# Cross-attention layer with top-6 routing and a 64-expert feed-forward block

A Trainium2 kernel in raw Bass, and a series of changes to it. Each change is traced through the code, then its result is given.

The kernel runs in two phases, attention with routing over four batches and then the experts, which pass rows through the DRAM tensors `x2_rows` and `table`. The expert phase runs 16 rounds of six steps: four experts and two halves of a shared expert, on five sets of 128 gathered rows. Weights arrive in four raw slots, are split into a high part by the scalar engine and a low part by the vector engine in three counted pieces, and feed three-product matmuls. The Pool engine gathers rows into `xg` and adds the results from `eo` into the output by indirect DMA. Each engine has its own program, pipelined a few steps ahead in places, and within a phase only semaphore counts such as `weights_split`, `eo_ready` and `rows_added` order them.

## The inputs

The reference program's inputs, by name, type and shape:

~~~text
x: float32 [4, 512, 512]
ctx_2048: float32 [4, 512, 512]
mask_BxSx4224_bf0: bool [4, 512, 1056]
L0_xattn_wq: float32 [512, 512]
L0_xattn_wk: float32 [512, 512]
L0_xattn_wv: float32 [512, 512]
L0_xattn_wo: float32 [512, 512]
L0_ffn_gate_w: float32 [64, 512]
L0_ffn_gate_up_proj: float32 [64, 512, 384]
L0_ffn_down_proj: float32 [64, 192, 512]
L0_ffn_shared_gate_w: float32 [384, 512]
L0_ffn_shared_up_w: float32 [384, 512]
L0_ffn_shared_down_w: float32 [512, 384]
~~~

## The kernel

This version passes the check below. Parts that the changes do not touch are left out, as marked.

~~~python
from contextlib import ExitStack
import numpy as np
import concourse.bass as bass
from concourse import mybir
F32 = mybir.dt.float32
F32R = mybir.dt.float32r
BF16 = mybir.dt.bfloat16
I32 = mybir.dt.int32
U32 = mybir.dt.uint32
ALU = mybir.AluOpType
ACT = mybir.ActivationFunctionType
AX = mybir.AxisListType
P = 128
B, S, D = 4, 512, 512
T = B * S
C = D // P
NT = S // P
KV = 2 * S
E, K, CAP = 64, 6, 128
I = 192
SI = 2 * I
EPS = 1e-5
SCALE = float(D) ** -0.5
ROWS = T + CAP
OVER = float(1 << 20)
BANKS = 4
FIRST = [("xnT", i) for i in range(NT)] + [("q", m) for m in range(C)] + [("k", m) for m in range(C)]
def groups_of(more):
    nxt = more * 1
    return (
        [("v", 0), ("v", 1), ("pT", 0), ("pT", 1), ("v", 2), ("pT", 2), ("pT", 3), ("v", 3)]
        + [("pT", n) for n in range(4, 2 * NT)]
        + [("xnT", 0), ("xnT", 1)] * nxt + [("av", m) for m in range(C)]
        + [("xnT", 2), ("xnT", 3)] * nxt + [("wo", i) for i in range(NT)]
        + [("q", 0), ("q", 1)] * nxt + [("x2T", i) for i in range(NT)] + [("q", 2), ("q", 3)] * nxt
        + [("logitsT", 0)] + [("k", 0)] * nxt + [("logits", 0)]
        + [("k", 1), ("k", 2), ("k", 3)] * nxt + [("pos", 0), ("pos", 1)]
    )
GROUPS = {"first": FIRST, True: groups_of(True), False: groups_of(False)}
PER = len(GROUPS[True])
assert PER % BANKS == 0 and len(FIRST) % BANKS == 0
AT = {key: {name: n for n, name in enumerate(groups)} for key, groups in GROUPS.items()}
SPLIT = {key: [g for g in groups if g[0] in ("xnT", "q", "k", "v", "pT", "av", "x2T")]
         for key, groups in GROUPS.items()}
SPLIT_AT = {key: {name: n for n, name in enumerate(groups)} for key, groups in SPLIT.items()}
FIRST_ITEMS = ["gate", "wq'", "wk'", "ctxT'", "wv'"]
ITEMS = ["ctx", "wo", "ctxT'", "wq'", "wk'", "wv'"]
WSLOT = {"wq'": 0, "wk'": 1, "wv'": 0, "wo": 1}
def place(b, key, group):
    return AT[key][group] if key == "first" else len(FIRST) + b * PER + AT[key][group]
def split_place(b, key, group):
    if key == "first":
        return SPLIT_AT[key][group]
    return len(SPLIT["first"]) + b * len(SPLIT[True]) + SPLIT_AT[key][group]
def item_place(b, key, name):
    return FIRST_ITEMS.index(name) if key == "first" else len(FIRST_ITEMS) + b * len(ITEMS) + ITEMS.index(name)
def wait_alone(eng, sem, value, passed):
    eng.wait_ge(sem, value)
    eng.sem_inc(passed, 1)
def attention_and_router(nc, ctx, t, table, x2_rows):
    def sb(name, shape, dt=F32):
        return ctx.enter_context(nc.sbuf_tensor(name, shape, dt))
    def sem(name):
        return ctx.enter_context(nc.semaphore(name))
    def pair(name, shape):
        return sb(name + "_hi", shape, F32R), sb(name + "_lo", shape, F32R)
# ... lines 67 to 118 left out
    bank = ctx.enter_context(nc.psum_tensor("bank", [P, BANKS, 512], F32))
    scores = ctx.enter_context(nc.psum_tensor("scores", [P, 2, KV], F32))
# ... lines 121 to 156 left out
    def flat(operand):
        return tuple(h[:, :, :].rearrange("p c n -> p (c n)") for h in operand)
    def weight(name):
        return tuple(h[:, WSLOT[name], :].rearrange("p (c n) -> p c n", n=D) for h in w)
    def item_dest(name):
        if name in WSLOT:
            return tuple(h[:, WSLOT[name], :] for h in w)
        return flat({"ctxT'": ctxT, "ctx": cx, "gate": gate}[name])
    def item_stage(b, key, name):
        parity = (FIRST_ITEMS.index(name) if key == "first"
                  else len(FIRST_ITEMS) + ITEMS.index(name)) % 2
        return stage[:, parity, 0:(C * E if name == "gate" else C * D)]
    def split_dest(group):
        kind, n = group
        if kind in ("xnT", "x2T"):
            return tuple(h[:, :, n * P:(n + 1) * P] for h in (xnT if kind == "xnT" else x2T))
        if kind == "pT":
            i, c = n // 2, (n % 2) * 4
            return tuple(h[:, c:c + 4, i * P:(i + 1) * P] for h in pT)
        to = {"q": qT, "k": kT, "v": v, "av": qT}[kind]
        return tuple(h[:, n:n + 1, :] for h in to)
    def bank_of(key, group):
        return bank[:, AT[key][group] % BANKS, :]
    def split_source(key, group):
        inner = P if group[0] in ("xnT", "x2T", "pT") else 512
        return bank_of(key, group).rearrange("p (c n) -> p c n", n=inner)
    @block.sync
    def _(sp):
        def load_item(b, key, name, source_batch=None):
            n = item_place(b, key, name)
            sp.wait_ge(item_low, n + 1)
            dst = item_stage(b, key, name)
            if name == "gate":
                src = t["gateT"]
            elif name == "ctxT'":
                src = t["ctxT"][source_batch]
            elif name == "ctx":
                dst = dst.rearrange("p (c n) -> p c n", n=D)
                src = ctx_v[source_batch]
            else:
                src = weight_source[name]
            parity = (FIRST_ITEMS.index(name) if key == "first"
                      else len(FIRST_ITEMS) + ITEMS.index(name)) % 2
            sp.dma_start(dst, src).then_inc(stage_loaded[parity], 16)
        def body(b, more):
            load_item(b, more, "ctx", b)
            load_item(b, more, "wo")
            if more:
                sp.wait_ge(group_taken, b * PER + len(FIRST) + BANKS)
                sp.dma_start(xn[:, :, :], x_v[b + 1]).then_inc(x_loaded, 16)
            sp.wait_ge(base_stored, b * 16 * NT + 16 * NT)
            sp.dma_start(res[:, :, :], x_v[b]).then_inc(res_loaded, 16)
            if more:
                for name in ("ctxT'", "wq'", "wk'"):
                    load_item(b, more, name, b + 1)
            for i in range(NT):
                sp.wait_ge(base_ready, b * NT + i + 1)
                sp.dma_start(out_v[b, i], res[:, i, :]).then_inc(base_stored, 16)
                sp.wait_ge(x2_ready, b * NT + i + 1)
                sp.dma_start(x2_v[b, i], x2[:, i, :]).then_inc(x2_stored, 16)
            if more:
                load_item(b, more, "wv'")
        sp.nop().then_inc(base_stored, 16 * NT)
        sp.dma_start(xn[:, :, :], x_v[0]).then_inc(x_loaded, 16)
        sp.wait_ge(const_ready, 1)
        for name in FIRST_ITEMS:
            load_item(0, "first", name, 0)
        pad_rows = pbuf[:, 0, 0:2 * E]
        zero_rows = pbuf[:, 1, 0:D]
        sp.dma_start(table.rearrange("(s e) b -> s (e b)", s=CAP), pad_rows).then_inc(pads_stored, 16)
        sp.dma_start(x2_rows[T:ROWS, :], zero_rows).then_inc(pads_stored, 16)
        sp.dma_start(t["out"][T:ROWS, :], zero_rows).then_inc(pads_stored, 16)
        with sp.Fori(0, B - 1) as b:
            body(b, True)
        body(B - 1, False)
        sp.wait_ge(base_stored, 16 * NT * (B + 1))
        sp.wait_ge(x2_stored, 16 * NT * B)
        sp.wait_ge(pads_stored, 48)
    @block.gpsimd
    def _(pool):
        steps = [0]
        def link(ins):
            steps[0] += 1
            ins.then_inc(pool_step, 1)
            pool.wait_ge(pool_step, steps[0])
# ... lines 242 to 262 left out
        def body(b, more):
# ... lines 264 to 266 left out
            for i in range(NT):
                pool.wait_ge(var_ready, b * (NT + 1) + 1 + (1 if more else 0) + i + 1)
                pool.tensor_tensor(rstd2[:, i:i + 1], veps2[:, i:i + 1], half[:, 0:1],
                                   ALU.pow).then_inc(rstd_ready, 1)
            wait_alone(pool, rows_ready, b + 1, passed)
            for i in range(NT):
                for k in range(K):
                    pool.indirect_dma_start(
                        out=table, out_offset=bass.IndirectOffsetOnAxis(ap=slot[:, i, k:k + 1], axis=0),
                        in_=rows[:, i, k, :], in_offset=None, bounds_check=E * CAP - 1,
                        oob_is_err=False).then_inc(scattered, 16)
# ... lines 278 to 287 left out
    def _(act):
        def high_item(b, key, name):
            n = (FIRST_ITEMS.index(name) if key == "first" else len(FIRST_ITEMS) + ITEMS.index(name))
            loads = n // 2 + 1 if key == "first" else b * (len(ITEMS) // 2) + n // 2 + 1
            act.wait_ge(stage_loaded[n % 2], loads * 16)
            act.activation(item_dest(name)[0], item_stage(b, key, name), ACT.Copy).then_inc(item_high, 1)
        def after(b, key, group):
            act.wait_ge(group_full, place(b, key, group) + 1)
        def high(b, key, group):
            after(b, key, group)
            act.activation(split_dest(group)[0], split_source(key, group), ACT.Copy).then_inc(high_done, 1)
        def body(b, more):
            def exp(i):
                act.wait_ge(negmax_ready, b * NT + i + 1)
                if i >= 2:
                    after(b, more, ("pT", 2 * (i - 2) + 1))
                act.activation(pbuf[:, i % 2, :], scores[:, i % 2, :], ACT.Exp,
                               bias=negmax[:, i:i + 1], scale=SCALE,
                               accum_out=rowsum[:, i:i + 1]).then_inc(exp_done, 1)
            def h(*groups):
                for group in groups:
                    high(b, more, group)
# ... lines 310 to 335 left out
            for i in range(NT):
# ... lines 337 to 341 left out
                act.activation(e8[:, i, :], top8[:, i, :], ACT.Exp,
                               bias=negtop[:, i:i + 1]).then_inc(router_exp, 1)
                if more and i < 3:
                    h(("k", i + 1))
            act.wait_ge(x2_stored, (b + 1) * 16 * NT)
# ... lines 347 to 361 left out
    def _(dve):
        LINKS = 54
# ... lines 364 to 366 left out
        def link(ins, alone=False):
            step[0] += 1
            ins.then_inc(vec_step, 1)
            if batch[0] is None:
                first[0] = step[0]
                dve.wait_ge(vec_step, step[0])
            elif alone:
                wait_alone(dve, vec_step, batch[0] * LINKS + first[0] + step[0], passed)
            else:
                dve.wait_ge(vec_step, batch[0] * LINKS + first[0] + step[0])
        def low_item(b, key, name):
            dve.wait_ge(item_high, item_place(b, key, name) + 1)
            hi, lo = item_dest(name)
            dve.tensor_tensor(lo, item_stage(b, key, name), hi.bitcast(F32),
                              ALU.subtract).then_inc(item_low, 1)
        def low(b, key, group):
            dve.wait_ge(high_done, split_place(b, key, group) + 1)
            hi, lo = split_dest(group)
            dve.tensor_tensor(lo, split_source(key, group), hi.bitcast(F32),
                              ALU.subtract).then_inc(group_taken, 1)
        def layernorm_stats():
            for i in range(NT):
                last = dve.bn_stats(stats[:, i, :], xn[:, i, :])
            link(last, alone=True)
            for i in range(NT):
                last = dve.bn_aggr(mv[:, i, :], stats[:, i, :])
            link(last)
            dve.tensor_scalar(veps[:, :], mv[:, :, 1], EPS, None, ALU.add).then_inc(var_ready, 1)
        def layernorm_apply():
            for i in range(NT):
                dve.tensor_scalar(xn[:, i, :], xn[:, i, :], mv[:, i, 0:1], rstd[:, i:i + 1],
                                  ALU.subtract, ALU.mult).then_inc(xn_ready, 1)
        def body(b, more):
            step[0] = 0
            batch[0] = b
            def after(group):
                dve.wait_ge(group_full, place(b, more, group) + 1)
            def l(*groups):
                for group in groups:
                    low(b, more, group)
            def maximum(i):
                dve.wait_ge(scores_full, b * NT + i + 1)
                link(dve.reduce_max(mx[:, i:i + 1], scores[:, i % 2, :], AX.X))
                dve.tensor_scalar(negmax[:, i:i + 1], mx[:, i:i + 1], -SCALE, None,
                                  ALU.mult).then_inc(negmax_ready, 1)
            def second_norm(i):
                dve.wait_ge(rstd_ready, b * (NT + 1) + 1 + (1 if more else 0) + i + 1)
                dve.tensor_scalar(x2[:, i, :], res[:, i, :], mv2[:, i, 0:1], rstd2[:, i:i + 1],
                                  ALU.subtract, ALU.mult).then_inc(x2_ready, 1)
            l(("v", 0))
            low_item(b, more, "ctx")
# ... lines 418 to 473 left out
            for i in range(NT):
# ... lines 475 to 486 left out
                dve.nop().then_inc(chosen_ready, 1)
                if more and i < 3:
                    l(("k", i + 1))
            for i in range(NT):
                after(("pos", i // 2))
                for k in range(K):
                    last = dve.scalar_tensor_tensor(
                        out=hot[:, k, :], in0=iota_e[:, :], scalar=argf[:, i, k:k + 1],
                        in1=bank_of(more, ("pos", i // 2))[:, (i % 2) * E:(i % 2 + 1) * E],
                        op0=ALU.is_equal, op1=ALU.mult, accum_out=posk[:, i, k:k + 1])
                link(last)
                if i % 2:
                    dve.nop().then_inc(group_taken, 1)
# ... lines 500 to 505 left out
            dve.wait_ge(slots_free, b + 1)
            dve.tensor_copy(slot[:, :, :], slotf[:, :, :])
            dve.tensor_copy(rows[:, :, :, 0], tok[:, :].unsqueeze(2).to_broadcast([P, NT, K]))
            link(dve.tensor_tensor(rows[:, :, :, 1], e8[:, :, 0:K],
# ... lines 510 to 512 left out
            link(dve.tensor_scalar(tok[:, :], tok[:, :], float(S), None, ALU.add))
            assert step[0] == (LINKS if more else LINKS - 2), step[0]
        dve.nop().then_inc(group_taken, BANKS)
        dve.nop().then_inc(item_low, 2)
# ... lines 517 to 536 left out
    def _(pe):
        def cols(n, width=P):
            return slice(n * width, (n + 1) * width)
        ALL = slice(None)
        def project(b, key, *groups):
            for group in groups:
                kind, m = group
                wt = weight("w" + kind + "'")
                claim(b, key, group)
                if kind == "v":
                    terms = [(at(xnT, ALL, c, cols(m)), at(wt, ALL, c, ALL)) for c in range(C)]
                else:
                    terms = [(at(wt, ALL, c, cols(m)), at(xnT, ALL, c, ALL)) for c in range(C)]
                chain(key, group, terms)
        def at(operand, *index):
            return tuple(h[index] for h in operand)
        def claim(b, key, group):
            pe.wait_ge(group_taken, place(b, key, group) + 1)
        def taken(b, key, group):
            pe.wait_ge(group_taken, place(b, key, group) + 1 + BANKS)
        def item(b, key, name):
            pe.wait_ge(item_low, item_place(b, key, name) + 1 + 2)
        def chain(key, group, terms):
            for n, (still, moving) in enumerate(terms):
                last = product(pe, bank_of(key, group), still, moving, n == 0, n == len(terms) - 1)
            last.then_inc(group_full, 1)
        def transposes(b, key, group, source):
            claim(b, key, group)
            for j in range(4):
                last = pe.transpose(bank_of(key, group)[:, cols(j)], source[:, cols(j)], ident[:, :])
            last.then_inc(group_full, 1)
        def body(b, more):
            def scores_of(i):
                if i >= 2:
                    pe.wait_ge(exp_done, b * NT + i - 1)
                for half_, keys in ((0, ctxT), (1, kT)):
                    for c in range(C):
                        last = product(pe, scores[:, i % 2, cols(half_, S)], at(qT, ALL, c, cols(i)),
                                       at(keys, ALL, c, ALL), c == 0, c == C - 1)
                last.then_inc(scores_full, 1)
            def pT_of(i):
                pe.wait_ge(exp_done, b * NT + i + 1)
                for n in (2 * i, 2 * i + 1):
                    transposes(b, more, ("pT", n), pbuf[:, i % 2, cols(n % 2, 512)])
            def next_xnT(*tiles):
                for i in tiles:
                    pe.wait_ge(xn_ready, (b + 1) * NT + i + 1)
                    transposes(b, more, ("xnT", i), xn[:, i, :])
            pe.wait_ge(item_low, b * len(ITEMS) + len(FIRST_ITEMS) + 2)
            project(b, more, ("v", 0))
            pe.wait_ge(group_taken, b * PER + len(FIRST) + BANKS)
            scores_of(0)
            scores_of(1)
# ... lines 590 to 602 left out
            for m in range(C):
                claim(b, more, ("av", m))
                chain(more, ("av", m), [(at(cx if c < C else v, ALL, c % C, cols(m)), at(pT, ALL, c, ALL))
                                        for c in range(2 * C)])
            if more:
# ... lines 608 to 625 left out
            for c in range(C):
                last = product(pe, bank_of(more, ("logitsT", 0))[0:E, :], at(gate, ALL, c, ALL),
                               at(x2T, ALL, c, ALL), c == 0, c == C - 1)
            last.then_inc(group_full, 1)
            if more:
                item(b, more, "wk'")
# ... lines 632 to 636 left out
            for i in range(NT):
# ... lines 638 to 641 left out
                pe.matmul(pos, before[:, :], chosen_b[:, i, :], start=True, stop=False)
                last = pe.matmul(pos, ones[:, :], earlier[:, i, :], start=False, stop=True)
                if i % 2:
                    last.then_inc(group_full, 1)
        pe.wait_ge(const_ready, 2)
        for i in range(NT):
# ... lines 648 to 656 left out
        body(B - 1, False)
def product(pe, out, still, moving, first, last):
    pe.matmul(out, still[0], moving[0], start=first, stop=False)
    pe.matmul(out, still[0], moving[1], start=False, stop=False)
    return pe.matmul(out, still[1], moving[0], start=False, stop=last)
def experts(nc, ctx, t, table, x2_rows):
    def sb(name, shape, dt=F32):
        return ctx.enter_context(nc.sbuf_tensor(name, shape, dt))
    def sem(name):
        return ctx.enter_context(nc.semaphore(name))
    def pair(name, shape):
        return sb(name + "_hi", shape, F32R), sb(name + "_lo", shape, F32R)
    U = 4
    SETS, STEPS = U + 1, U + 2
    ROUNDS = E // U
    assert ROUNDS == T // P
    GU = C * 2 * I
    HP = 2 * P
    RAW = 4
    PIECES = 3
    XGT = (0, 1, 0, 1, 2)
    gu_raw = sb("gu_raw", [P, RAW, GU])
    dn_raw = sb("dn_raw", [P, RAW, 2 * D])
    gu = pair("gu", [P, U, GU])
    sgu = pair("sgu", [P, 2, GU])
    dn = sb("dn_hi", [P, U, 2 * D], F32R), sb("dn_lo", [P, U, D], F32R)
    sdn = sb("sdn_hi", [P, 2, 2 * D], F32R), sb("sdn_lo", [P, 2, D], F32R)
    tab = sb("tab", [P, E, 2])
    own = sb("own", [P, ROUNDS])
    idx_all = sb("idx_all", [P, E + ROUNDS], I32)
    idx_in = sb("idx_in", [P, SETS], I32)
    idx_out = sb("idx_out", [P, SETS], I32)
    xg = sb("xg", [P, SETS, D])
    xgT = pair("xgT", [P, 3, D])
    silu = sb("silu", [P, 2, I])
    hid = sb("hid", [P, 2, HP])
    hidT = pair("hidT", [P, 2, HP])
    eo = sb("eo", [P, SETS, D])
    ident = sb("ident_e", [P, P])
    ps_xgT = ctx.enter_context(nc.psum_tensor("ps_xgT", [P, 2, 512], F32))
    ps_gu = ctx.enter_context(nc.psum_tensor("ps_gu", [P, 2, 512], F32))
    ps_hidT = ctx.enter_context(nc.psum_tensor("ps_hidT", [P, 2, 512], F32))
    ps_dn = ctx.enter_context(nc.psum_tensor("ps_dn", [P, 2, 512], F32))
    raw_loaded = [sem(f"raw_loaded{i}") for i in range(RAW)]
    gathered = [sem(f"gathered{i}") for i in range(SETS)]
    tab_loaded = sem("tab_loaded")
    own_ready = sem("own_ready")
    idx_ready = sem("idx_ready")
    ident_step = sem("ident_step")
    idx_copied = sem("idx_copied")
    weights_high = sem("weights_high")
    weights_split = sem("weights_split")
    xgT_full = sem("xgT_full")
    xgT_high = sem("xgT_high")
    xgT_low = sem("xgT_low")
    gu_full = sem("gu_full")
    silu_ready = sem("silu_ready")
    hid_made = sem("hid_made")
    hidT_full = sem("hidT_full")
    hidT_high = sem("hidT_high")
    hidT_low = sem("hidT_low")
    dn_full = sem("dn_full")
    eo_ready = sem("eo_ready")
    added = sem("added")
    rows_added = sem("rows_added")
    passed = sem("passed_e")
    block = ctx.enter_context(nc.Block())
    def run(eng, step):
        with eng.Fori(0, ROUNDS - 1) as j:
            for q in range(STEPS):
                step(j, q, 2 * STEPS)
        for q in range(STEPS):
            step(ROUNDS - 1, q, STEPS - 1 - q)
    def later(j, q, d):
        return j + (q + d) // STEPS, (q + d) % STEPS
    def new_rows(q, d, behind):
        return behind >= d and (q + d) % STEPS != U + 1
    def rows_of(q):
        return min(q, U)
    def hidden_step(j, q):
        return j * STEPS + q
    FIRST_WEIGHTS = [("shared", 0), ("shared", 1)] + [("expert", u) for u in range(U)]
    def weights_at(e):
        return e + 2
    def raw_slot(u):
        return (u + 2) % RAW
    def split_target(kind, n):
        to_gu, to_dn = (sgu, sdn) if kind == "shared" else (gu, dn)
        return tuple(h[:, n, :] for h in to_gu), tuple(h[:, n, :] for h in to_dn)
    def pieces_of(j, q):
        return [(p % PIECES, j + 1, p // PIECES) for p in (2 * q, 2 * q + 1)]
    def gu_part(part):
        return slice(part * GU // 2, (part + 1) * GU // 2)
    @block.sync
    def _(sp):
        def load(kind, e, slot, order=None):
            if order is not None:
                sp.wait_ge(weights_split, (order - RAW + 1) * PIECES)
            guv, dnv = ((t["gate_up"][e], t["down"][e]) if kind == "expert"
                        else (t["shared_gate_up"][e], t["shared_down"][e]))
            sp.dma_start(gu_raw[:, slot, :].rearrange("p (c n) -> p c n", n=2 * I),
                         guv.rearrange("(c p) n -> p c n", p=P)).then_inc(raw_loaded[slot], 16)
            sp.dma_start(dn_raw[:, slot, 0:D], dnv[0:P, :]).then_inc(raw_loaded[slot], 16)
            sp.dma_start(dn_raw[0:I - P, slot, D:2 * D], dnv[P:I, :]).then_inc(raw_loaded[slot], 16)
        sp.dma_start(tab[:, :, :].rearrange("p e b -> p (e b)"),
                     table.rearrange("(s e) b -> s (e b)", s=CAP)).then_inc(tab_loaded, 16)
        for m, (kind, n) in enumerate(FIRST_WEIGHTS):
            load(kind, n, m % RAW, m if m >= RAW else None)
        def step(j, q, behind):
            if q < U and behind > STEPS:
                e = (j + 1) * U + q
                load("expert", e, raw_slot(q), weights_at(e))
        run(sp, step)
    @block.gpsimd
    def _(pool):
        pool.iota(own[:, :], [[P, ROUNDS]], base=0, channel_multiplier=1,
                  allow_small_or_imprecise_dtypes=True).then_inc(own_ready, 1)
        pool.memset(ident[:, :], 0.0).then_inc(ident_step, 1)
        pool.wait_ge(ident_step, 1)
        pool.affine_select(out=ident[:, :], in_=ident[:, :], compare_op=ALU.not_equal, fill=1.0,
                           base=0, pattern=[[-1, P]], channel_multiplier=1).then_inc(ident_step, 1)
        pool.nop().then_inc(rows_added, SETS)
        def column(j, i):
            return j * U + i if i < U else j + E
        def gather(j, i, copies):
            pool.tensor_copy(idx_in[:, i:i + 1], idx_all[:, bass.ds(column(j, i), 1)]).then_inc(idx_copied, 1)
            wait_alone(pool, idx_copied, copies, passed)
            pool.indirect_dma_start(
                out=xg[:, i, :], out_offset=None, in_=x2_rows,
                in_offset=bass.IndirectOffsetOnAxis(ap=idx_in[:, i:i + 1], axis=0)).then_inc(gathered[i], 16)
        pool.wait_ge(idx_ready, 1)
        for i in range(SETS):
            gather(0, i, i + 1)
        def step(j, q, behind):
            if q == U:
                return
            i = rows_of(q)
            r = j * SETS + i
            in_loop = behind > STEPS
            copies = SETS + (2 * r if in_loop else 2 * (ROUNDS - 1) * SETS + i)
            if in_loop:
                wait_alone(pool, xgT_full, r + 1, passed)
                gather(j + 1, i, copies + 1)
                copies = copies + 1
            pool.wait_ge(rows_added, r + SETS)
            pool.tensor_copy(idx_out[:, i:i + 1], idx_all[:, bass.ds(column(j, i), 1)]).then_inc(idx_copied, 1)
            wait_alone(pool, idx_copied, copies + 1, passed)
            wait_alone(pool, eo_ready, r + 1 + 3, passed)
            pool.indirect_dma_start(
                out=t["out"], out_offset=bass.IndirectOffsetOnAxis(ap=idx_out[:, i:i + 1], axis=0),
                in_=eo[:, i, :], in_offset=None, compute_op=ALU.add).then_inc(added, 16)
            pool.wait_ge(added, (r + 1) * 16)
            pool.sem_inc(rows_added, 1)
        run(pool, step)
    @block.scalar
    def _(act):
        def piece(kind, n, part, slot, loads):
            to_gu, to_dn = split_target(kind, n)
            if part == 0:
                act.wait_ge(raw_loaded[slot], loads * 48)
            if part < 2:
                act.activation(to_gu[0][:, gu_part(part)], gu_raw[:, slot, gu_part(part)],
                               ACT.Copy).then_inc(weights_high, 1)
            else:
                act.activation(to_dn[0][:, 0:D], dn_raw[:, slot, 0:D], ACT.Copy)
                act.activation(to_dn[0][0:I - P, D:2 * D], dn_raw[0:I - P, slot, D:2 * D],
                               ACT.Copy).then_inc(weights_high, 1)
        def pieces_first(*numbers):
            for m in numbers:
                for part in range(PIECES):
                    piece(*FIRST_WEIGHTS[m], part, m % RAW, m // RAW + 1)
        def high_xgT(j, q):
            i = rows_of(q)
            act.wait_ge(xgT_full, j * SETS + i + 1)
            act.activation(xgT[0][:, XGT[i], :], ps_xgT[:, i % 2, :], ACT.Copy).then_inc(xgT_high, 1)
        def high_hidT(j, q):
            act.wait_ge(hidT_full, hidden_step(j, q) + 1)
            act.activation(hidT[0][:, q % 2, :], ps_hidT[:, q % 2, 0:HP], ACT.Copy).then_inc(hidT_high, 1)
        def gate(j, q):
            act.wait_ge(gu_full, hidden_step(j, q) + 1)
            act.activation(silu[:, q % 2, :], ps_gu[:, q % 2, 0:I], ACT.Silu).then_inc(silu_ready, 1)
        pieces_first(0, 1, 2)
        high_xgT(0, 0)
        high_xgT(0, 1)
        gate(0, 0)
        pieces_first(3)
        high_xgT(0, 2)
        gate(0, 1)
        high_xgT(0, 3)
        high_hidT(0, 0)
        pieces_first(4, 5)
        def step(j, q, behind):
            if behind >= 1:
                high_hidT(*later(j, q, 1))
            if q != U:
                i = rows_of(q)
                act.wait_ge(dn_full, j * SETS + i + 1)
                act.wait_ge(rows_added, j * SETS + i + 1)
                scale = tab[:, bass.ds(j * U + q, 1), 1] if q < U else 1.0
                act.activation(eo[:, i, :], ps_dn[:, i % 2, :], ACT.Copy, scale=scale).then_inc(eo_ready, 1)
            if behind > STEPS:
                for part, jj, u in pieces_of(j, q):
                    piece("expert", u, part, raw_slot(u), jj + (u + 2) // RAW + 1)
            if behind >= 2:
                gate(*later(j, q, 2))
            if new_rows(q, 4, behind):
                high_xgT(*later(j, q, 4))
        run(act, step)
    @block.vector
    def _(dve):
        dve.nop().then_inc(eo_ready, 3)
        dve.wait_ge(own_ready, 1)
        dve.tensor_copy(idx_all[:, E:E + ROUNDS], own[:, :])
        dve.wait_ge(tab_loaded, 16)
        dve.tensor_copy(idx_all[:, 0:E], tab[:, :, 0]).then_inc(idx_ready, 1)
        def subtract(lo, x, hi):
            return dve.tensor_tensor(lo, x, hi.bitcast(F32), ALU.subtract)
        def piece(kind, n, part, slot, order):
            to_gu, to_dn = split_target(kind, n)
            dve.wait_ge(weights_high, order * PIECES + part + 1)
            if part < 2:
                last = subtract(to_gu[1][:, gu_part(part)], gu_raw[:, slot, gu_part(part)],
                                to_gu[0][:, gu_part(part)])
            else:
                subtract(to_dn[1], dn_raw[:, slot, 0:D], to_dn[0][:, 0:D])
                last = subtract(to_dn[0][I - P:P, D:2 * D], dn_raw[0:I - P, slot, D:2 * D],
                                to_dn[0][0:I - P, D:2 * D])
            last.then_inc(weights_split, 1)
        def pieces_first(*numbers):
            for m in numbers:
                for part in range(PIECES):
                    piece(*FIRST_WEIGHTS[m], part, m % RAW, m)
        def low_xgT(j, q):
            i = rows_of(q)
            dve.wait_ge(xgT_high, j * SETS + i + 1)
            subtract(xgT[1][:, XGT[i], :], ps_xgT[:, i % 2, :], xgT[0][:, XGT[i], :]).then_inc(xgT_low, 1)
        def low_hidT(j, q):
            dve.wait_ge(hidT_high, hidden_step(j, q) + 1)
            subtract(hidT[1][:, q % 2, :], ps_hidT[:, q % 2, 0:HP], hidT[0][:, q % 2, :]).then_inc(hidT_low, 1)
        def up(j, q):
            dve.wait_ge(silu_ready, hidden_step(j, q) + 1)
            dve.tensor_tensor(hid[:, q % 2, 0:I], silu[:, q % 2, :], ps_gu[:, q % 2, I:2 * I], ALU.mult)
            dve.tensor_tensor(hid[:, q % 2, I:HP], silu[:, q % 2, P:I], ps_gu[:, q % 2, I + P:2 * I],
                              ALU.mult).then_inc(hid_made, 1)
        pieces_first(0, 1, 2)
        low_xgT(0, 0)
        low_xgT(0, 1)
        up(0, 0)
        pieces_first(3)
        low_xgT(0, 2)
        up(0, 1)
        low_xgT(0, 3)
        low_hidT(0, 0)
        pieces_first(4, 5)
        def step(j, q, behind):
            if behind >= 1:
                low_hidT(*later(j, q, 1))
            pieces = [(u, part, raw_slot(u), weights_at(jj * U + u)) for part, jj, u in pieces_of(j, q)]
            if behind > STEPS:
                piece("expert", *pieces[0])
            if behind >= 2:
                up(*later(j, q, 2))
            if behind > STEPS:
                piece("expert", *pieces[1])
            if new_rows(q, 4, behind):
                low_xgT(*later(j, q, 4))
        run(dve, step)
    @block.tensor
    def _(pe):
        def cols(n, width=P):
            return slice(n * width, (n + 1) * width)
        def weights(q):
            kind, n = ("expert", q) if q < U else ("shared", q - U)
            return split_target(kind, n)
        def wait_for_pieces(j, q, pieces):
            pe.wait_ge(weights_split, (weights_at(j * U + q) if q < U else q - U) * PIECES + pieces)
        def transpose_rows(j, q):
            i = rows_of(q)
            pe.wait_ge(gathered[i], (j + 1) * 16)
            for c in range(C):
                last = pe.transpose(ps_xgT[:, i % 2, cols(c)], xg[:, i, cols(c)], ident[:, :])
            last.then_inc(xgT_full, 1)
        def gate_up(j, q):
            i = rows_of(q)
            pe.wait_ge(xgT_low, j * SETS + i + 1)
            wait_for_pieces(j, q, 2)
            w_gu, _ = weights(q)
            for c in range(C):
                last = product(pe, ps_gu[:, q % 2, 0:2 * I], [h[:, XGT[i], cols(c)] for h in xgT],
                               [h[:, cols(c, 2 * I)] for h in w_gu], c == 0, c == C - 1)
            last.then_inc(gu_full, 1)
        def transpose_hidden(j, q):
            pe.wait_ge(hid_made, hidden_step(j, q) + 1)
            for c in range(2):
                last = pe.transpose(ps_hidT[:, q % 2, cols(c)], hid[:, q % 2, cols(c)], ident[:, :])
            last.then_inc(hidT_full, 1)
        def down(j, q):
            i = rows_of(q)
            pe.wait_ge(hidT_low, hidden_step(j, q) + 1)
            wait_for_pieces(j, q, PIECES)
            pe.wait_ge(eo_ready, j * SETS + i + (3, 1, 2, 2, 2)[i])
            out = ps_dn[:, i % 2, :]
            (h_hi, h_lo), (w_hi, w_lo) = [h[:, q % 2, :] for h in hidT], weights(q)[1]
            product(pe, out, (h_hi[:, 0:P], h_lo[:, 0:P]), (w_hi[:, 0:D], w_lo), q != U + 1, False)
            pe.matmul(out, h_hi[:, P:HP], w_hi[:, D:2 * D], start=False, stop=False)
            last = pe.matmul(out, h_lo[0:I - P, P:HP], w_hi[0:I - P, D:2 * D], start=False, stop=q != U)
            if q != U:
                last.then_inc(dn_full, 1)
        pe.wait_ge(ident_step, 2)
        transpose_rows(0, 0)
        transpose_rows(0, 1)
        gate_up(0, 0)
        transpose_rows(0, 2)
        gate_up(0, 1)
        transpose_rows(0, 3)
        transpose_hidden(0, 0)
        def step(j, q, behind):
            down(j, q)
            if behind >= 1:
                transpose_hidden(*later(j, q, 1))
            if behind >= 2:
                gate_up(*later(j, q, 2))
            if new_rows(q, 4, behind):
                transpose_rows(*later(j, q, 4))
        run(pe, step)
def build(nc, t):
    table = nc.dram_tensor("table", (E * CAP, 2), F32, kind="Internal").ap()
    x2_rows = nc.dram_tensor("x2_rows", (ROWS, D), F32, kind="Internal").ap()
    with ExitStack() as ctx:
        attention_and_router(nc, ctx, t, table, x2_rows)
    with ExitStack() as ctx:
        experts(nc, ctx, t, table, x2_rows)
def kernel(x, ctx_2048, mask_BxSx4224_bf0, L0_xattn_wq, L0_xattn_wk, L0_xattn_wv, L0_xattn_wo,
# ... lines 990 to 993 left out
    def chunked(w):
        n = w.shape[1]
        return np.ascontiguousarray(w.reshape(-1, P, n).transpose(1, 0, 2).reshape(P, -1))
    def arr(a):
        return np.asarray(a)
# ... lines 999 to 1016 left out
    t = {name: nc.dram_tensor(name + "_in", a.shape, mybir.dt.from_np(a.dtype), kind="ExternalInput").ap()
         for name, a in arrays.items()}
    t["out"] = nc.dram_tensor("out_rows", (ROWS, D), F32, kind="ExternalOutput").ap()
# ... lines 1020 to 1023 left out
~~~

## The check

Each version is built for the chip and then run in the instruction-level simulator with its race detector on. The run must end, and the outputs must be finite and agree with the reference within bounds. A version can fail by a data race (a PSUM bank conflict among them), a semaphore race, a deadlock, NaN or inf, wrong values, a read of memory that it has not written, or a refusal by the build. The simulator fills memory that was never written with NaN and refuses most reads of bytes that still belong to an earlier tile.

## Change 1, to the kernel above

~~~diff
--- before.py
+++ after.py
@@ -784,27 +784,29 @@
             pool.indirect_dma_start(
                 out=xg[:, i, :], out_offset=None, in_=x2_rows,
                 in_offset=bass.IndirectOffsetOnAxis(ap=idx_in[:, i:i + 1], axis=0)).then_inc(gathered[i], 16)
+        def copy_idx_out(j, i, copies):
+            pool.tensor_copy(idx_out[:, i:i + 1], idx_all[:, bass.ds(column(j, i), 1)]).then_inc(idx_copied, 1)
+            wait_alone(pool, idx_copied, copies, passed)
         pool.wait_ge(idx_ready, 1)
         for i in range(SETS):
             gather(0, i, i + 1)
+        copy_idx_out(0, 0, SETS + 1)
         def step(j, q, behind):
             if q == U:
                 return
             i = rows_of(q)
             r = j * SETS + i
             in_loop = behind > STEPS
-            copies = SETS + (2 * r if in_loop else 2 * (ROUNDS - 1) * SETS + i)
-            if in_loop:
-                wait_alone(pool, xgT_full, r + 1, passed)
-                gather(j + 1, i, copies + 1)
-                copies = copies + 1
-            pool.wait_ge(rows_added, r + SETS)
-            pool.tensor_copy(idx_out[:, i:i + 1], idx_all[:, bass.ds(column(j, i), 1)]).then_inc(idx_copied, 1)
-            wait_alone(pool, idx_copied, copies + 1, passed)
+            copies = SETS + 1 + (2 * r if in_loop else 2 * (ROUNDS - 1) * SETS + i)
             wait_alone(pool, eo_ready, r + 1 + 3, passed)
             pool.indirect_dma_start(
                 out=t["out"], out_offset=bass.IndirectOffsetOnAxis(ap=idx_out[:, i:i + 1], axis=0),
                 in_=eo[:, i, :], in_offset=None, compute_op=ALU.add).then_inc(added, 16)
+            if in_loop:
+                gather(j + 1, i, copies + 1)
+                copies = copies + 1
+            if in_loop or i < U:
+                copy_idx_out(j + (i + 1) // SETS, (i + 1) % SETS, copies + 1)
             pool.wait_ge(added, (r + 1) * 16)
             pool.sem_inc(rows_added, 1)
         run(pool, step)
~~~

The Pool engine now issues each scatter-add first, then the next round's gather and the next `idx_out` copy, and drops its waits on `xgT_full` and `rows_added`. Two things are to be checked: whether `eo_ready` at `r + 1 + 3` implies that the transposes of `xg[:, i, :]` have finished before `gather` overwrites it, and whether the `copies` thresholds equal the `idx_copied` increments in every round.

`dve.nop().then_inc(eo_ready, 3)` adds 3 and the scalar engine adds 1 per set, so r + 4 needs evacuation r. That evacuation waits for `dn_full` at r + 1, raised by the last matmul of `down` for round j, set i. `transpose_rows` for this set stands earlier in the tensor program, and the Trainium skill, "TensorE: Matmul & The Clock Gate", states that matmuls, which PE transposes are, complete in program order. So `xg[:, i, :]` is free, and so is `idx_in`, because those transposes waited for `gathered[i]`. The transposes of the new rows follow that `down` by one or two steps, so no circle forms.

The prologue makes 5 + 1 = 6 copies. Each loop step adds two and waits for 6 + 2r + 1 and 6 + 2r + 2. After 75 steps the count is 156, which is 6 + 2 * 15 * 5. In the last round sets 0 to 3 wait for 157 + i and add one each. The column copied for r + 1 last served scatter r - 4, whose own step passed `pool.wait_ge(added, (r + 1) * 16)`. That wait, in every step, also keeps two scatter-adds from being in flight together, so the dropped wait on `rows_added`, which Pool itself raises after it, ordered nothing more.

Verdict: it passes the check.

Result: the version passed the check.

## Change 2, on top of change 1

~~~diff
--- before.py
+++ after.py
@@ -706,6 +706,7 @@
     idx_copied = sem("idx_copied")
     weights_high = sem("weights_high")
     weights_split = sem("weights_split")
+    lower_rows = sem("lower_rows")
     xgT_full = sem("xgT_full")
     xgT_high = sem("xgT_high")
     xgT_low = sem("xgT_low")
@@ -752,6 +753,7 @@
         def load(kind, e, slot, order=None):
             if order is not None:
                 sp.wait_ge(weights_split, (order - RAW + 1) * PIECES)
+                sp.wait_ge(lower_rows, order - RAW + 1)
             guv, dnv = ((t["gate_up"][e], t["down"][e]) if kind == "expert"
                         else (t["shared_gate_up"][e], t["shared_down"][e]))
             sp.dma_start(gu_raw[:, slot, :].rearrange("p (c n) -> p c n", n=2 * I),
@@ -787,10 +789,18 @@
         def copy_idx_out(j, i, copies):
             pool.tensor_copy(idx_out[:, i:i + 1], idx_all[:, bass.ds(column(j, i), 1)]).then_inc(idx_copied, 1)
             wait_alone(pool, idx_copied, copies, passed)
+        def lower(kind, n, slot, order):
+            to_hi = split_target(kind, n)[1][0]
+            wait_alone(pool, weights_high, (order + 1) * PIECES, passed)
+            pool.tensor_tensor(to_hi[I - P:P, D:2 * D], dn_raw[0:I - P, slot, D:2 * D],
+                               to_hi[0:I - P, D:2 * D].bitcast(F32), ALU.subtract).then_inc(lower_rows, 1)
+            wait_alone(pool, lower_rows, order + 1, passed)
         pool.wait_ge(idx_ready, 1)
         for i in range(SETS):
             gather(0, i, i + 1)
         copy_idx_out(0, 0, SETS + 1)
+        for m in range(len(FIRST_WEIGHTS) - 1):
+            lower(*FIRST_WEIGHTS[m], m % RAW, m)
         def step(j, q, behind):
             if q == U:
                 return
@@ -807,6 +817,11 @@
                 copies = copies + 1
             if in_loop or i < U:
                 copy_idx_out(j + (i + 1) // SETS, (i + 1) % SETS, copies + 1)
+            if q == 0:
+                lower("expert", U - 1, raw_slot(U - 1), weights_at(j * U + U - 1))
+            elif in_loop and q != 2:
+                u = q // 2
+                lower("expert", u, raw_slot(u), weights_at((j + 1) * U + u))
             pool.wait_ge(added, (r + 1) * 16)
             pool.sem_inc(rows_added, 1)
         run(pool, step)
@@ -856,11 +871,14 @@
                 act.wait_ge(rows_added, j * SETS + i + 1)
                 scale = tab[:, bass.ds(j * U + q, 1), 1] if q < U else 1.0
                 act.activation(eo[:, i, :], ps_dn[:, i % 2, :], ACT.Copy, scale=scale).then_inc(eo_ready, 1)
+            pieces = [("expert", u, part, raw_slot(u), jj + (u + 2) // RAW + 1)
+                      for part, jj, u in pieces_of(j, q)]
             if behind > STEPS:
-                for part, jj, u in pieces_of(j, q):
-                    piece("expert", u, part, raw_slot(u), jj + (u + 2) // RAW + 1)
+                piece(*pieces[0])
             if behind >= 2:
                 gate(*later(j, q, 2))
+            if behind > STEPS:
+                piece(*pieces[1])
             if new_rows(q, 4, behind):
                 high_xgT(*later(j, q, 4))
         run(act, step)
@@ -880,13 +898,11 @@
                 last = subtract(to_gu[1][:, gu_part(part)], gu_raw[:, slot, gu_part(part)],
                                 to_gu[0][:, gu_part(part)])
             else:
-                subtract(to_dn[1], dn_raw[:, slot, 0:D], to_dn[0][:, 0:D])
-                last = subtract(to_dn[0][I - P:P, D:2 * D], dn_raw[0:I - P, slot, D:2 * D],
-                                to_dn[0][0:I - P, D:2 * D])
+                last = subtract(to_dn[1], dn_raw[:, slot, 0:D], to_dn[0][:, 0:D])
             last.then_inc(weights_split, 1)
         def pieces_first(*numbers):
             for m in numbers:
-                for part in range(PIECES):
+                for part in range(PIECES - (m == len(FIRST_WEIGHTS) - 1)):
                     piece(*FIRST_WEIGHTS[m], part, m % RAW, m)
         def low_xgT(j, q):
             i = rows_of(q)
@@ -913,13 +929,16 @@
         def step(j, q, behind):
             if behind >= 1:
                 low_hidT(*later(j, q, 1))
-            pieces = [(u, part, raw_slot(u), weights_at(jj * U + u)) for part, jj, u in pieces_of(j, q)]
-            if behind > STEPS:
-                piece("expert", *pieces[0])
+            def piece_of(part, jj, u):
+                piece("expert", u, part, raw_slot(u), weights_at(jj * U + u))
+            if q == 0:
+                piece_of(PIECES - 1, j, U - 1)
+            elif behind > STEPS:
+                piece_of(*pieces_of(j, q - 1)[1])
             if behind >= 2:
                 up(*later(j, q, 2))
             if behind > STEPS:
-                piece("expert", *pieces[1])
+                piece_of(*pieces_of(j, q)[0])
             if new_rows(q, 4, behind):
                 low_xgT(*later(j, q, 4))
         run(dve, step)
@@ -956,6 +975,7 @@
             i = rows_of(q)
             pe.wait_ge(hidT_low, hidden_step(j, q) + 1)
             wait_for_pieces(j, q, PIECES)
+            pe.wait_ge(lower_rows, (weights_at(j * U + q) if q < U else q - U) + 1)
             pe.wait_ge(eo_ready, j * SETS + i + (3, 1, 2, 2, 2)[i])
             out = ps_dn[:, i % 2, :]
             (h_hi, h_lo), (w_hi, w_lo) = [h[:, q % 2, :] for h in hidT], weights(q)[1]
~~~

The subtraction filling the lower rows of the second down-projection block moves from the vector engine to Pool, counted by `lower_rows`, and the scalar and vector engines' weight pieces are rescheduled. Two things are to be checked: whether `lower` writes `to_hi[I - P:P, D:2 * D]` only after the previous `down` has read it, and whether every `weights_high`, `weights_split` and `lower_rows` wait is reachable and matches its piece.

At Pool step (j, q) `lower` comes after `wait_alone(pool, eo_ready, r + 1 + 3, passed)`, which needs `dn_full` from `down(j, q)`. Steps q = 1, 3 and 5 rewrite u = 0, 1 and 2 for the next round, last read by `down(j, 0)`, `down(j, 1)` and `down(j, 2)`. Step q = 0 rewrites u = 3, last read by `down(j - 1, 3)`. Each read stands no later than `down(j, q)` in tensor order, so it is over. `sp.wait_ge(lower_rows, order - RAW + 1)` keeps the raw slot until Pool has read it.

The prologue leaves `weights_high` at 18, `weights_split` at 17 and `lower_rows` at 5. A loop round adds 12, 12 and 4, and the last adds 0, 1 and 1: 198, 198 and 66, exactly what order 65 needs. The vector engine keeps piece order, with part 2 of u = 3 at q = 0 against 12j + 18. `lower` waits for 12j + 18, 21, 24 and 27 at q = 0, 1, 3 and 5; the scalar engine reaches the last three in steps 1, 2 and 4. `down(j, 3)` needs `lower_rows` at 4j + 6, made in Pool step (j, 0), which waits for no `down` after `down(j, 0)`, and `weights_split` at 12j + 18, made in vector step (j, 0) after `low_hidT(j, 1)`, whose transposes are issued before `down(j, 3)`.

Verdict: it passes the check.

Result: the version passed the check.

## Change 3, to the kernel above

~~~diff
--- before.py
+++ after.py
@@ -854,11 +854,14 @@
                 act.wait_ge(rows_added, j * SETS + i + 1)
                 scale = tab[:, bass.ds(j * U + q, 1), 1] if q < U else 1.0
                 act.activation(eo[:, i, :], ps_dn[:, i % 2, :], ACT.Copy, scale=scale).then_inc(eo_ready, 1)
+            pieces = [("expert", u, part, raw_slot(u), jj + (u + 2) // RAW + 1)
+                      for part, jj, u in pieces_of(j, q)]
             if behind > STEPS:
-                for part, jj, u in pieces_of(j, q):
-                    piece("expert", u, part, raw_slot(u), jj + (u + 2) // RAW + 1)
+                piece(*pieces[0])
             if behind >= 2:
                 gate(*later(j, q, 2))
+            if behind > STEPS:
+                piece(*pieces[1])
             if new_rows(q, 4, behind):
                 high_xgT(*later(j, q, 4))
         run(act, step)
@@ -878,9 +881,7 @@
                 last = subtract(to_gu[1][:, gu_part(part)], gu_raw[:, slot, gu_part(part)],
                                 to_gu[0][:, gu_part(part)])
             else:
-                subtract(to_dn[1], dn_raw[:, slot, 0:D], to_dn[0][:, 0:D])
-                last = subtract(to_dn[0][I - P:P, D:2 * D], dn_raw[0:I - P, slot, D:2 * D],
-                                to_dn[0][0:I - P, D:2 * D])
+                last = subtract(to_dn[1], dn_raw[:, slot, 0:D], to_dn[0][:, 0:D])
             last.then_inc(weights_split, 1)
         def pieces_first(*numbers):
             for m in numbers:
~~~

The scalar engine now runs `gate` between its two weight pieces, and the vector engine's last piece keeps only the subtraction into `to_dn[1]`. Two things are to be checked: whether rows `I - P:P` of columns `D:2 * D` in `dn_hi` and `sdn_hi` are written before `down` reads them, and whether the new scalar order leaves every `weights_high` and `silu_ready` wait reachable.

The scalar engine's part 2 writes `to_dn[0][:, 0:D]` and `to_dn[0][0:I - P, D:2 * D]`, which is rows 0 to 63 of the second block. The vector engine's part 2 now writes only `to_dn[1]`. So rows 64 to 127 of columns `D:2 * D` in `dn_hi` and `sdn_hi` have no writer. `down(0, 0)` waits for `hidT_low` at 1, `weights_split` at 2 * 3 + 3 = 9 and `eo_ready` at 3. The prologue supplies them all, since each piece still adds one. `product` reads written blocks. Next `pe.matmul(out, h_hi[:, P:HP], w_hi[:, D:2 * D], start=False, stop=False)` reads all 128 partitions of `dn_hi`, 64 of them unwritten. `down` reads the shared `sdn_hi` later, at q = 4 and 5. A chip would add stale bytes in place of the low weights.

In a loop step the scalar order is first piece, `gate`, second piece, and the vector order is first piece, `up`, second piece, so each `weights_high` and `silu_ready` wait follows its increment's order. The tightest `gate_up`, in step (j + 1, 1), needs `weights_split` at 12j + 29, reached in vector step (j, 5), so `gate` never waits for a piece behind it. That place holds; the unwritten rows decide.

Verdict: it reads memory that it has not written, or goes out of bounds.

Result: the version read memory that it had not written, or went out of bounds.

~~~text
RuntimeError: Attempt to read data for sbuf tensor dn_hi (id: 69) accessed memory that's potentially conflicting with
  - kT_hi (line 62, 
~~~
